# A change to a kernel

A Trainium2 kernel in raw Bass. Each change is traced through the code before it is run; then its result is given, and at the end why.

## The inputs

From the reference program:

~~~python
kernel_name = 'mk_gnn_preln_d1_gnn_r32_729cb2'
~~~

The reference program's inputs, by name, type and shape:

~~~text
x: float32 [3125, 160]
src: int32 [50000]
dst: int32 [50000]
edge_attr_4: float32 [50000, 4]
node_vec1: float32 [3125, 1]
L0_gnn_wm000: float32 [64, 1, 64]
L0_gnn_wm011: float32 [64, 1, 32]
L0_gnn_wm101: float32 [32, 1, 32]
L0_gnn_wm110: float32 [32, 1, 64]
L0_gnn_lm0: float32 [64, 64]
L0_gnn_lm1: float32 [32, 32]
L0_gnn_wu000: float32 [64, 64, 64]
L0_gnn_wu011: float32 [64, 32, 32]
L0_gnn_wu101: float32 [32, 64, 32]
L0_gnn_wu110: float32 [32, 32, 64]
L0_gnn_lu0: float32 [64, 64]
L0_gnn_lu1: float32 [32, 32]
~~~

## The kernel

This version passes the check below. Parts that the changes do not touch are left out, as marked.

~~~python
from contextlib import ExitStack
import numpy as np
import concourse.bass as bass
from concourse import mybir
def gnn_layer(nc, x, src, dst, edge_attr, wm000, wm011, wm101, wm110, lm0, lm1,
              wu000, wu011, wu101, wu110, lu0, lu1, out):
    f32, i32 = mybir.dt.float32, mybir.dt.int32
    ALU, ACT, AX = mybir.AluOpType, mybir.ActivationFunctionType, mybir.AxisListType
    N, D = x.shape
    E = src.shape[0]
    M0, M1 = lm0.shape[0], lm1.shape[0]
    V = 3 * M1
    P = 128
    NB = 25
    B = N // NB
    assert B * NB == N and B <= P and M0 + V == D
    NS = -(-NB // 2)
    REC = 6
    PP, T, W, SPLIT = 121, 16, 8, 2
    HT = T // 2
    LEN = PP * T
    assert (LEN + NS * (W - 1)) // W <= SPLIT * P
    NL = -(-E // LEN)
    EC = NL * T
    NHL = 2 * NL
# ... lines 26 to 30 left out
    NLP = NL + NL % 2
# ... lines 32 to 35 left out
    GT = 2
    GWIN = GT * P // W
    WINDOWS = min(NL * ((LEN + NS * (W - 1)) // W), (E + NL * NS * (W - 1)) // W)
    NG = (WINDOWS + NS * (GWIN - 1)) // GWIN
    NT = NG * GT
    DUMP = NG * GWIN
    NROW = DUMP + NL * SPLIT * P
    NJ = -(-NG // P)
    NSLOT = 8
    NPART = 2
    AHEAD = 2
    ZB, ZS, ZH, TW = D, 2 * D, 2 * D + M1, 2 * D + M1 + V
    ZW = TW + V
    GW = D + M1
# ... lines 50 to 57 left out
    TQ = 4
    HC = 16
    VA = M0 - 2 * HC
    VF = 16
    NTC = C0 - HC
    UL = P // M1
# ... lines 64 to 69 stand in the diff
    h_dram = nc.dram_tensor("h_dram", (N, D), f32, kind="Internal").ap()
    h0t_dram = nc.dram_tensor("h0t_dram", (NB, M0, B), f32, kind="Internal").ap()
    h1t_dram = nc.dram_tensor("h1t_dram", (NB, M1, 3, B), f32, kind="Internal").ap()
    rec_dram = nc.dram_tensor("rec_dram", (NROW, WREC), f32, kind="Internal").ap()
    gblk_dram = nc.dram_tensor("gblk_dram", (NJ, P), i32, kind="Internal").ap()
    SPLITS = ((0, 112), (112, B))
    ctx = ExitStack()
    with ctx:
        def sb(name, shape, dt=f32):
            return ctx.enter_context(nc.sbuf_tensor(name, shape, dt))
        def sem(name):
            return ctx.enter_context(nc.semaphore(name))
        hx_sb = sb("hx_sb", [B, NB, D])
        ident = sb("ident", [P, P])
        gblk_i = sb("gblk_i", [P, NJ * P], i32)
        s = {n: sem(n) for n in (
            "nodes_loaded", "src_loaded", "dst_loaded", "attrs_loaded", "zero_sent", "pads_set",
# ... lines 87 to 95 stand in the diff
        h_sb = eb("h_sb", [B, NB, D])
        src_i = eb("src_i", [PP, EC], i32)
        dst_i = eb("dst_i", [PP, EC], i32)
# ... lines 99 to 128 left out
        X2 = eb("X2", [PP, NL, 2, NS])
# ... lines 130 to 133 left out
        gsm_i = eb("gsm_i", [P, NJ], i32)
# ... lines 135 to 140 left out
        scattered = [sem(f"scattered{i}") for i in range(RING)]
# ... lines 142 to 150 left out
        qcol = eb("qcol", [P, SPLIT])
        dump = eb("dump", [P, NLP])
        gnum = eb("gnum", [P, NJ])
# ... lines 154 to 161 stand in the diff
        U1 = eb("U1", [V, 3 * V])
        cps = early.enter_context(nc.psum_tensor("count_prefix", [P, 2, 512], f32))
        psH = early.enter_context(nc.psum_tensor("psH", [P, 512], f32))
        psTab = early.enter_context(nc.psum_tensor("psTab", [P, 2, 512], f32))
        tab_stored = [sem(f"tab_stored{i}") for i in range(TABS)]
        n_small = []
        pconst = early.enter_context(nc.psum_tensor("psum_consts", [P, 512], f32))
        iw_ps = pconst[:, 0:P]
        ic_ps = pconst[:, P:P + NCOMBO]
# ... lines 171 to 182 stand in the diff
            @block.sync
            def _(sp):
                sp.wait_ge(s["pads_set"], 1)
                for r0, r1 in ((0, 112), (112, FULL)):
                    sp.dma_start(src_i[r0:r1, :], src[r0 * EC:r1 * EC].rearrange("(p t) -> p t", t=EC)
# ... lines 188 to 191 left out
                for r0, r1 in ((0, 112), (112, FULL)):
                    sp.dma_start(dst_i[r0:r1, :], dst[r0 * EC:r1 * EC].rearrange("(p t) -> p t", t=EC)
                                 ).then_inc(s["dst_loaded"], 16)
                    sp.dma_start(ea[r0:r1, :, :].rearrange("p t c -> p (t c)"),
                                 edge_attr[r0 * EC:r1 * EC, :].rearrange("(p t) c -> p (t c)", t=EC)
# ... lines 197 to 203 left out
                for r0, r1 in SPLITS:
                    sp.dma_start(hx_sb[r0:r1, :, :], xv[r0:r1, :, :]).then_inc(s["nodes_loaded"], 16)
# ... lines 206 to 214 left out
                for k in range(3):
                    rows = slice(k * M1, (k + 1) * M1)
                    for c, of in enumerate((lm1, wm101[:, 0, :], lu1)):
                        load_small(U1[rows, c * V + k * M1:c * V + (k + 1) * M1], of)
                n_small.append(len(small))
                sp.wait_ge(s["consts_made"], 17)
                sp.wait_ge(s["rows_spread"], 1)
                pieces = DUMP * WREC // (P * ZCOL)
# ... lines 223 to 239 stand in the diff
                        sp.dma_start(h1t_dram[b, :, k, :], h1T[k * M1:(k + 1) * M1, slot, :]).then_inc(h0T_stored[slot], 16)
# ... lines 241 to 256 stand in the diff
                pool.memset(src_i[r0:PP, TAIL:EC], NS * 2 * B).then_inc(s["pads_set"], 1)
                pool.memset(dst_i[r0:PP, TAIL:EC], 0).then_inc(s["pads_set"], 1)
                pool.memset(ea[r0:PP, TAIL:EC, :], 0.0).then_inc(s["pads_set"], 1)
# ... lines 260 to 285 left out
                row(zeros[:, :].rearrange("p (r f) -> p r f", f=REC)[:, :, 1], [[1, ZCOL // REC]], 0, ZSTEP
                    ).then_inc(s["rows_spread"], 1)
# ... lines 288 to 291 left out
                pool.tensor_tensor(U1[:, 2 * V:], U1[:, 2 * V:], ident[0:V, 0:V], ALU.add).then_inc(s["U_ready"], 1)
                def add_x(b):
                    pool.wait_ge(s["tab_copied"], b + 1)
                    pool.tensor_tensor(hx_sb[:, b, 0:M0].rearrange("p (i f) -> p i f", i=2),
                                       hx_sb[:, b, 0:M0].rearrange("p (i f) -> p i f", i=2),
                                       tab[:, b % TABS, 2 * D:512].rearrange("p (i f) -> p i f", f=M1)[:, 1:6:4, :],
                                       ALU.add).then_inc(s["x_added"], 1)
                    pool.tensor_tensor(hx_sb[:, b, M0:D].rearrange("p (u k) -> p u k", k=3),
                                       hx_sb[:, b, M0:D].rearrange("p (u k) -> p u k", k=3),
                                       tab[:, b % TABS, 2 * D + M0:3 * D].rearrange("p (k u) -> p u k", k=3),
                                       ALU.add).then_inc(s["x_added"], 1)
                for i in range(NL + LAG):
                    if i % 2 == 1 and i < NL:
# ... lines 305 to 308 left out
                        cs = slice(i * T, (i + 1) * T)
                        recs = recs_of(i).rearrange("p (t c f) -> p t c f", c=NCOMBO, f=REC)
                        pool.tensor_tensor(
                            recs, marks[:, i // 2 % 2, :, :].unsqueeze(3).broadcast_to([PP, T, NCOMBO, REC]),
                            rec[:, cs, None, :].broadcast_to([PP, T, NCOMBO, REC]), ALU.mult
# ... lines 314 to 329 left out
                for r in range(RING):
                    pool.wait_ge(scattered[r], 16 * SPLIT * ((NL - r + RING - 1) // RING))
            @block.scalar
            def _(act):
# ... lines 334 to 341 left out
                for part, c in ((U0[:, 0:M0], 1 / np.sqrt(M0)), (U0[:, M0:2 * M0 + M1], 1 / np.sqrt(FAN_M)),
                                (U0[:, 2 * M0 + M1:], 1 / np.sqrt(M0)), (U1[:, 0:V], 1 / np.sqrt(M1)),
                                (U1[:, V:2 * V], 1 / np.sqrt(FAN_M)), (U1[:, 2 * V:], 1 / np.sqrt(M1))):
                    act.activation(part, part, ACT.Copy, scale=float(c)).then_inc(s["U_scaled"], 1)
                act.wait_ge(s["nodes_loaded"], 32)
                for b in range(NB):
                    act.activation(h_sb[:, b, :], hx_sb[:, b, :], ACT.Copy, accum_out=sums_x[:, 0, b:b + 1]
                                   ).then_inc(s["means_ready"], 1)
                act.wait_ge(s["means_ready"], NB)
                act.activation(nrm[:, 0, :], sums_x[:, 0, :], ACT.Copy, scale=-1.0 / D).then_inc(s["means_ready"], 1)
                act.wait_ge(s["means_ready"], NB + 1)
                for b in range(NB):
                    act.activation(h_sb[:, b, :], hx_sb[:, b, :], ACT.Square, bias=nrm[:, 0, b:b + 1],
                                   accum_out=sums_x[:, 1, b:b + 1]).then_inc(s["squares_ready"], 1)
                act.wait_ge(s["squares_ready"], NB)
                act.wait_ge(s["consts_made"], 18)
# ... lines 358 to 368 stand in the diff
                    slot = b % 2
                    act.wait_ge(s["tab_ready"], b + 1)
# ... lines 371 to 373 left out
                    act.activation(tab[:, b % TABS, :], psTab[0:B, slot, :], ACT.Copy).then_inc(s["tab_copied"], 1)
# ... lines 375 to 386 left out
                def relu(b):
                    act.activation(h_sb[:, b, 0:M0], hx_sb[:, b, 0:M0], ACT.Relu, bias=nrm[:, 3, b:b + 1],
                                   scale=nrm[:, 2, b:b + 1]).then_inc(s["h_ready"], 1)
# ... lines 390 to 401 stand in the diff
                            copy_table(b - 1)
                        copy_turned(b)
                stage_list(NL - 1)
                copy_table(NB - 1)
            @block.tensor
            def _(pe):
                pe.wait_ge(s["consts_made"], 17)
                pe.wait_ge(s["counts_ready"], 1)
                for i in range(2):
                    part = cnt[:, i * HALF_L:(i + 1) * HALF_L, :].rearrange("p l b -> p (l b)")
                    cols = slice(i * 256, i * 256 + HALF_L * NS)
                    pe.matmul(cps[:, 1, cols], ones[0:PP, :], part, start=True, stop=True)
                    last = pe.matmul(cps[0:PP, 0, cols], lower[0:PP, 0:PP], part, start=True, stop=True)
                last.then_inc(s["prefix_ready"], 1)
                def sum_list(i):
# ... lines 417 to 423 left out
                    for t in range(T):
                        last = pe.matmul(psS[0:n, i % 2, 0:P], recs[:, t * n:(t + 1) * n], wins[:, t * P:(t + 1) * P],
                                         start=t == 0, stop=t == T - 1)
                    last.then_inc(s["lists_summed"], 1)
                def turn_block(b):
                    pe.wait_ge(s["h_ready"], 2 * b + 2)
                    if b > 0:
                        pe.wait_ge(s["hT_copied"], 2 * b)
                    pe.transpose(psH[0:V, 128:128 + B], h_sb[:, b, M0:D], ident[0:B, 0:B])
                    pe.transpose(psH[0:M0, 0:B], h_sb[:, b, 0:M0], ident[0:B, 0:B]).then_inc(s["h_turned"], 1)
                def multiply_block(b):
                    slot = b % 2
                    pe.wait_ge(s["hT_copied"], 2 * b + 2)
# ... lines 437 to 443 stand in the diff
                    pe.matmul(to[:, 3 * D:512], h0, U0[:, 3 * M0:], start=True, stop=True)
                    pe.matmul(thirds[:, :, M0:D], h1, U1[:, :].rearrange("p (i f) -> p i f", i=3),
                              start=True, stop=True).then_inc(s["tab_ready"], 1)
# ... lines 447 to 452 left out
                pe.wait_ge(s["ranked"], 1)
                for i in range(NL):
# ... lines 455 to 461 left out
                turn_list(NL - 1)
                multiply_block(NB - 1)
            @block.vector
            def _(dve):
# ... lines 466 to 480 left out
                link(dve.tensor_tensor(OH[:, :, :, :], iota_b[0:PP, None, None, :].broadcast_to([PP, HT, NHL, NS]),
                                       bv.rearrange("p h t -> p t h").unsqueeze(3).broadcast_to([PP, HT, NHL, NS]),
# ... lines 483 to 488 left out
                dve.tensor_tensor(cnt[:, 0:NL, :], c2[:, :, 0, :], c2[:, :, 1, :], ALU.add).then_inc(s["counts_ready"], 1)
# ... lines 490 to 506 left out
                dve.sem_inc(s["ranked"], 1)
# ... lines 508 to 510 left out
                def rank_lists(l0, l1):
                    h0, h1 = 2 * l0, 2 * l1
# ... lines 513 to 526 left out
                def place_windows():
# ... lines 528 to 554 left out
                    dve.sem_inc(s["places_ready"], 1)
# ... lines 556 to 559 left out
                    dve.tensor_scalar(gsm_i[:, :], gsm[:, :, NS], float(NS - 1), None, ALU.min
                                      ).then_inc(s["gblk_ready"], 1)
                def build_list(i):
# ... lines 563 to 568 left out
                    last = dve.tensor_tensor(wins, iw_ps[0:PP, None, :].broadcast_to([PP, T, P]),
                                             winh[:, cs].unsqueeze(2).broadcast_to([PP, T, P]), ALU.is_equal)
                    if i % 2 == 1:
                        last.then_inc(s["lists_built"], 1)
                        return
                    n[0] += 1
                    last.then_inc(s["v"], 1)
# ... lines 576 to 590 left out
                def norms():
                    dve.wait_ge(s["std_ready"], 1)
                    link(dve.reciprocal(nrm[:, 2, :], nrm[:, 1, :]))
                    dve.tensor_tensor(nrm[:, 3, :], nrm[:, 0, :], nrm[:, 2, :], ALU.mult).then_inc(s["norm_ready"], 1)
# ... lines 595 to 605 left out
        def lb(name, shape, dt=f32):
            return ctx.enter_context(nc.sbuf_tensor(name, shape, dt))
# ... lines 608 to 615 left out
        hs_in = [sem("hs_in0"), sem("hs_in1")]
        h0T_in = [sem("h0T_in0"), sem("h0T_in1")]
        hb_in = sem("hb_in")
        h1b_in = [sem("h1b_in0"), sem("h1b_in1")]
# ... lines 620 to 623 left out
        Z = sums.enter_context(nc.sbuf_tensor("Z", [P, NSLOT, GT, ZW], f32))
# ... lines 625 to 628 left out
        gp = sums.enter_context(nc.psum_tensor("G_part", [P, NPART, 512], f32))
        q = {n: sem(n) for n in (
            "numbers_made", "G_zeroed", "G_added", "one_hots", "products", "distances", "G_part_ready",
            "rv_step", "indices_made", "weights_loaded", "weights_scaled")}
        gathered = [sem(f"gathered{i}") for i in range(NSLOT)]
        assert NSLOT % NPART == 0
        LOADS = (0, 4, 16, 40, 80, 130, 180, NG)
        recs_loaded = [sem(f"recs_loaded{i}") for i in range(len(LOADS) - 1)]
# ... lines 637 to 639 left out
        def load_of(g):
            return [c for c in range(len(LOADS) - 1) if LOADS[c] <= g < LOADS[c + 1]][0]
        with sums, nc.Block() as block:
            @block.sync
            def _(sp):
                for c in range(len(LOADS) - 1):
                    g0, g1 = LOADS[c], LOADS[c + 1]
                    sp.dma_start(rec_all[:, g0 * GT:g1 * GT, :].rearrange("p (g j) f -> p g (j f)", j=GT),
                                 slots_of[:, g0:g1, :]).then_inc(recs_loaded[c], 16)
                wl = q["weights_loaded"]
                sp.dma_start(W110[:, :], wm110[:, 0, :]).then_inc(wl, 16)
                for i in range(2):
                    sp.dma_start(W0[i * M0:(i + 1) * M0, 0:HC, :],
                                 wu000[i * HC:(i + 1) * HC].rearrange("u v w -> v u w")).then_inc(wl, 16)
                sp.dma_start(W0[:, HC:C0, :],
                             wu000[2 * HC:M0].rearrange("u v w -> (u v) w").rearrange("(c p) w -> p c w", p=P)
# ... lines 656 to 662 left out
                hv = h_dram.rearrange("(b p) f -> p b f", p=B)
                for i in range(2):
                    sp.dma_start(hb[i * M0:(i + 1) * M0, :, :].rearrange("p u n -> p (u n)")[:, None, :],
                                 h0t_dram[0:1, i * HC:(i + 1) * HC, :].rearrange("b u n -> b (u n)")[None, :, :]
                                 .broadcast_to([M0, 1, HC * B])).then_inc(hb_in, 16)
                for f in range(2):
                    for i in range(UL):
                        sp.dma_start(h1b[i * M1:(i + 1) * M1, f * C1 // 2:(f + 1) * C1 // 2, :, :].rearrange("p c k n -> p (c k n)")[:, None, :],
                                     h1t_dram[0:1, i * C1 + f * C1 // 2:i * C1 + (f + 1) * C1 // 2].rearrange(
                                         "b c k n -> b (c k n)")[None, :, :].broadcast_to([M1, 1, C1 // 2 * 3 * B])
                                     ).then_inc(h1b_in[f], 16)
                for b in range(2):
                    for r0, r1 in SPLITS:
                        sp.dma_start(hs[r0:r1, b, :], hv[r0:r1, b, :]).then_inc(hs_in[b], 16)
# ... lines 677 to 679 left out
            def _(pool):
                pool.iota(nodes[:, :], pattern=[[1, 2 * B]], base=1, channel_multiplier=0,
                          allow_small_or_imprecise_dtypes=True).then_inc(q["numbers_made"], 1)
# ... lines 683 to 689 stand in the diff
                        t = g * GT + j
                        pool.indirect_dma_start(
                            Z[:, slot, j, 0:TW], None, table,
                            bass.IndirectOffsetOnAxis(ap=idx[:, t:t + 1], axis=0)).then_inc(gathered[slot], 16)
            @block.scalar
            def _(act):
                def make_indices(c):
                    act.wait_ge(recs_loaded[c], 16)
                    ts = slice(LOADS[c] * GT, LOADS[c + 1] * GT)
                    act.activation(idx[:, ts], rec_all[:, ts, 1], ACT.Copy).then_inc(q["indices_made"], 1)
# ... lines 700 to 703 left out
                act.wait_ge(q["numbers_made"], 2)
                for g in range(NG):
                    slot, turn = g % NSLOT, g // NSLOT
# ... lines 707 to 713 stand in the diff
                        act.activation(O[:, slot, j, :], nodes[:, :], ACT.Abs, bias=rec_all[:, g * GT + j, 0:1],
                                       scale=-1.0).then_inc(q["distances"], 1)
# ... lines 716 to 730 left out
            def _(pe):
                for g in range(NG):
# ... lines 733 to 737 left out
                    for i in range(2):
                        to = gp[0:B, slot % NPART, i * GW:(i + 1) * GW]
                        for j in range(GT):
                            of = O[:, slot, j, i * B:(i + 1) * B]
                            pe.matmul(to, of, Z[:, slot, j, 0:GW], start=j == 0, stop=False)
                            last = pe.matmul(to[:, M0:D], of, Z[:, slot, j, TW:ZW], start=False, stop=j == GT - 1)
                    last.then_inc(q["G_part_ready"], 1)
            @block.vector
            def _(dve):
                dve.memset(G[:, :, :], 0.0).then_inc(q["G_zeroed"], 1)
                dve.wait_ge(q["G_zeroed"], 1)
                def products(g):
# ... lines 750 to 756 stand in the diff
                    dve.tensor_tensor(zs[:, :, TW:ZW].rearrange("p j (k u) -> p j k u", k=3),
                                      zs[:, :, None, ZS:ZH].broadcast_to([P, GT, 3, M1]), vecs, ALU.mult
                                      ).then_inc(q["products"], 1)
                    for j in range(GT):
                        dve.scalar_tensor_tensor(Z[:, slot, j, 0:D], Z[:, slot, j, ZB:ZS], rec_all[:, g * GT + j, 5:6],
                                                 Z[:, slot, j, 0:D], ALU.mult, ALU.add).then_inc(q["products"], 1)
                    dve.wait_ge(q["rv_step"], g + 1)
                    dve.wait_ge(q["products"], (GT + 2) * g + GT + 1)
                    dve.tensor_reduce(zs[:, :, D:GW], rv[:, h, :, :, :].rearrange("p j k u -> p j u k"), AX.X, ALU.add
                                      ).then_inc(q["products"], 1)
                def add(g, at):
# ... lines 768 to 771 left out
                    dve.tensor_tensor(G[0:B, bass.ds(at, 1), :], G[0:B, bass.ds(at, 1), :],
                                      gp[0:B, part:part + 1, 0:2 * GW], ALU.add).then_inc(q["G_added"], 1)
                for g in range(AHEAD):
                    products(g)
                for g0 in range(0, NG, NSLOT):
                    m = min(NSLOT, NG - g0)
                    at = nc.values_load_multi_w_load_instructions(
                        gblk_i[0:1, g0:g0 + m], engines=[mybir.EngineType.DVE], min_val=0, max_val=NS - 1,
                        skip_runtime_bounds_check_because="VectorE made it as a count, clamped to NS - 1")[1]
# ... lines 781 to 785 left out
        def ub(name, shape):
            return up.enter_context(nc.sbuf_tensor(name, shape, f32))
        Gs = ub("Gs", [B, 2, GW])
        G_nodes = G[:, :, :].rearrange("p s (i f) -> p (s i) f", i=2)
        vT = ub("vT", [M1, 2, B])
        a1s = ub("a1_repeated", [B, 2, 3, P])
        a_sb = ub("agg", [B, 2, D])
        a00 = ub("a00", [B, 2, 2, M0])
        a0T = ub("a0T", [P, 2, B])
        pairsT = ub("pairsT", [P, 2, HC, B])
# ... lines 796 to 798 left out
        PT = ub("PT", [P, 2, TQ, B])
        sumT = ub("sumT", [P, 2, B])
        fold = ub("fold", [P, M0])
        prod = ub("prod", [B, 2, 3, M1, 2, M1])
        vsum = ub("vsum", [B, 2, 3, M1])
        res = ub("res", [B, 2, D])
        psA = up.enter_context(nc.psum_tensor("psA", [P, 2, 512], f32))
        psO = up.enter_context(nc.psum_tensor("psO", [P, 2, 512], f32))
        psT = up.enter_context(nc.psum_tensor("psT", [P, 2, 512], f32))
        psP = up.enter_context(nc.psum_tensor("psP", [P, 2, 512], f32))
        u = {n: sem(n) for n in (
            "block_staged", "preparing", "prepared", "T_ready", "T_used", "kinds_added", "vsum_ready", "scalars_ready", "vectors_ready", "pairs_by_vector", "pairs_by_pool", "rows_paired",
            "chunks_transposed", "chunks_copied", "chunks_summed", "res_stored",
            "loads_begun", "fold_made", "sums_copied", "out0_ready",
# ... lines 813 to 816 left out
        stored = [sem("stored0"), sem("stored1")]
# ... lines 818 to 840 left out
        def has(b):
            return not isinstance(b, int) or b < NB
        def pairs_free(b):
            return 1 if isinstance(b, int) and b == 0 else b * NQ - NQ + 2
        def vectors(a, slot):
            return a[:, slot, M0:D].rearrange("p (k u) -> p k u", k=3)
        with up, nc.Block() as block:
            @block.scalar
            def _(act):
                act.sem_inc(u["chunks_copied"], 2)
                act.sem_inc(u["prepared"], 1)
                act.sem_inc(u["rows_paired"], VF)
                def stage(b, slot):
                    act.activation(Gs[:, slot, :], G_nodes[0:B, bass.ds(b, 1), :].rearrange("p b f -> p (b f)"),
                                   ACT.Copy).then_inc(u["block_staged"], 1)
                    act.activation(a1s[:, slot, :, :].rearrange("p k (i v) -> p k i v", v=M1),
                                   G_nodes[0:B, bass.ds(b, 1), M0:D].rearrange("p b (k v) -> p (b k) v", v=M1)
                                   .unsqueeze(2).broadcast_to([B, 3, UL, M1]), ACT.Copy).then_inc(u["block_staged"], 1)
                def prepare(b, slot, part):
                    act.wait_ge(u["preparing"], 3 * b + 1 + part)
# ... lines 861 to 867 stand in the diff
                    elif part == 1:
                        copy(a_sb[:, slot, :], psA[0:B, 0, 0:D])
                        copy(a00[:, slot, :, :], psA[0:B, 0, None, 0:M0].broadcast_to([B, 2, M0]))
                    else:
                        copy(a0T[:, slot, :], psA[:, 1, 0:B])
                def pair(b, slot, r):
                    row = 2 * HC + r
# ... lines 875 to 881 left out
                def step(b, slot, nxt):
                    for c in range(NQ):
# ... lines 884 to 891 left out
                        if c == GT_AT - 1 and has(b + 2):
                            stage(b + 2, slot)
                        if c == GT_AT and has(b + 2):
# ... lines 895 to 899 left out
                for i in range(2):
                    half = slice(i * M0, (i + 1) * M0)
# ... lines 902 to 910 left out
            def _(pe):
                pe.sem_inc(u["chunks_summed"], 2)
                idn = ident[0:B, 0:B]
                def prepare(b, slot, part):
# ... lines 915 to 921 stand in the diff
                        pe.wait_ge(u["prepared"], NPREP * b + 2)
                        pe.matmul(psA[0:B, 0, 0:D], idn, Gs[:, slot, 0:D], start=True, stop=False)
# ... lines 924 to 929 stand in the diff
                    if not isinstance(b, int) or b > 0 or i > 0:
                        pe.wait_ge(u["T_used"], 4 * b + 2 * i)
                    pe.wait_ge(u["prepared"], NPREP * b + 6)
                    pe.wait_ge(h0T_in[slot], (b - slot) * 8 + 16)
                    outs = HM * M1 // 2
                    for part in range(2):
                        cols = slice(part * outs, (part + 1) * outs)
                        for kind in (1, 0):
                            rows = slice(0, M0) if kind else slice(M0, P)
                            of = a0T if kind else h0T_u
                            last = pe.matmul(psT[0:B, kind, cols], of[rows, slot, :],
                                             W1[rows, i * HM + part * HM // 2:i * HM + (part + 1) * HM // 2, :]
                                             .rearrange("p w u -> p (w u)"), start=True, stop=True)
                    last.then_inc(u["T_ready"], 1)
# ... lines 944 to 947 left out
                def step(b, slot):
                    nxt = b + 1 if has(b + 1) else None
                    pe.wait_ge(u["pairs_by_vector"], b + 1)
                    pe.wait_ge(u["scalars_ready"], b + 1)
                    chunks = iter(range(NSUM))
                    def sum_chunk(pairs_T, ch):
                        turn = next(chunks)
                        half = slice(turn % 2 * M0, (turn % 2 + 1) * M0)
                        return pe.matmul(psO[half, slot, 0:B], W0[:, ch, :], pairs_T,
                                         start=turn < 2, stop=turn >= NSUM - 2)
                    for c in range(NQ + 1):
                        if c < NQ:
                            pe.wait_ge(u["chunks_copied"], b * NQ + c + 1)
                            if isinstance(b, int) and b == 0 and 2 * TQ * c >= VA - VF:
                                pe.wait_ge(u["first_rows_paired"], 1)
                            else:
                                pe.wait_ge(u["rows_paired"], VA * b + 2 * TQ * (c + 1) + VF * (isinstance(b, int) and b == 0))
                            for m in range(TQ):
                                ch = c * TQ + m
                                last = pe.transpose(psP[:, c % 2, m * B:(m + 1) * B],
                                                    pairs[:, slot, ch * P:(ch + 1) * P], idn)
                            last.then_inc(u["chunks_transposed"], 1)
                        if c == AGG_AT and nxt is not None:
                            prepare(nxt, 1 - slot, 1)
# ... lines 972 to 978 stand in the diff
                        if nxt is not None and c == FIRST_AT:
                            products(nxt, 1 - slot, 0)
                        for ch in range(HC * c // (NQ + 1), HC * (c + 1) // (NQ + 1)):
# ... lines 982 to 985 left out
                        if c == 1 and (not isinstance(b, int) or b > 0):
                            fold_sums(b - 1, 1 - slot)
                        if c > 0:
                            pe.wait_ge(u["chunks_copied"], b * NQ + c + 2)
                            for m in range(TQ):
                                last = sum_chunk(PT[:, (c - 1) % 2, m, :], HC + (c - 1) * TQ + m)
                            last.then_inc(u["chunks_summed"], 1)
# ... lines 993 to 999 stand in the diff
                fold_sums(NB - 1, (NB - 1) % 2)
            @block.gpsimd
            def _(pool):
                def make_pairs(b, slot):
                    pool.wait_ge(u["prepared"], NPREP * b + 3)
                    for f in range(2):
                        pool.wait_ge(h1b_in[f], b * 64 + 64)
                        if f == 0:
                            pool.wait_ge(u["chunks_summed"], pairs_free(b))
                        cs = slice(f * C1 // 2, (f + 1) * C1 // 2)
                        pool.tensor_tensor(qT[:, slot, cs, :, :].rearrange("p c k n -> p c (k n)"),
                                           h1b[:, cs, :, :].rearrange("p c k n -> p c (k n)"),
                                           a1r[:, slot, None, :, :].rearrange("p c k n -> p c (k n)").broadcast_to([P, C1 // 2, 3 * B]),
# ... lines 1013 to 1024 stand in the diff
                                       ).then_inc(u["vectors_ready"], 1)
                def step(b, slot):
                    last = isinstance(b, int) and b == NB - 1
                    if not last:
                        make_pairs(b + 1, 1 - slot)
                    if not isinstance(b, int) or b > 1:
# ... lines 1031 to 1033 left out
                make_pairs(0, 0)
# ... lines 1035 to 1039 left out
            def _(dve):
                dve.sem_inc(u["scalars_ready"], 2)
                def make_pairs(b, slot):
                    dve.wait_ge(u["prepared"], NPREP * b + 6)
# ... lines 1044 to 1050 stand in the diff
                    ws = slice(i * HM, (i + 1) * HM)
                    for kind in (1, 0):
# ... lines 1053 to 1059 stand in the diff
                            psT[0:B, kind, :].rearrange("p (w c) -> p w c", c=M1)[:, None, :, :].broadcast_to(
                                [B, 3, HM, M1]),
# ... lines 1062 to 1068 stand in the diff
                    dve.wait_ge(u["res_stored"], b + 1)
                    dve.tensor_tensor(res[:, slot, None, 0:M0], psO[0:B, slot, None, P:P + M0], hx_sb[:, at, 0:M0], ALU.add
                                      ).then_inc(u["scalars_ready"], 1)
# ... lines 1072 to 1083 stand in the diff
                                  hs[:, 0, M0 - VF:M0].unsqueeze(2).broadcast_to([B, VF, M0]),
                                  a_sb[:, 0, None, 0:M0].broadcast_to([B, VF, M0]), ALU.mult
                                  ).then_inc(u["first_rows_paired"], 1)
# ... lines 1087 to 1091 left out
            def _(sp):
                sp.sem_inc(u["res_stored"], 2)
                def load_hb(b):
                    for i in range(2):
                        rows = h0t_dram[bass.ds(b, 1), i * HC:(i + 1) * HC, :].rearrange("b u n -> b (u n)")
                        sp.dma_start(hb[i * M0:(i + 1) * M0, :, :].rearrange("p u n -> p (u n)")[:, None, :],
                                     rows[None, :, :].broadcast_to([M0, 1, HC * B])).then_inc(hb_in, 16)
                def load_h1b(b, f):
                    for i in range(UL):
                        rows = h1t_dram[bass.ds(b, 1), i * C1 + f * C1 // 2:i * C1 + (f + 1) * C1 // 2].rearrange("b c k n -> b (c k n)")
                        sp.dma_start(h1b[i * M1:(i + 1) * M1, f * C1 // 2:(f + 1) * C1 // 2, :, :].rearrange("p c k n -> p (c k n)")[:, None, :],
                                     rows[None, :, :].broadcast_to([M1, 1, C1 // 2 * 3 * B])).then_inc(h1b_in[f], 16)
                def load_h(b, slot):
                    for r0, r1 in SPLITS:
                        sp.dma_start(hs[r0:r1, slot, None, :],
                                     h_dram.rearrange("(b p) f -> p b f", p=B)[r0:r1, bass.ds(b, 1), :]
# ... lines 1108 to 1111 left out
                def store(b, slot):
                    sp.wait_ge(u["scalars_ready"], b + 3)
                    sp.sem_inc(u["loads_begun"], 1)
                    sp.wait_ge(u["vectors_ready"], b + 1)
# ... lines 1116 to 1121 stand in the diff
                    if has(b + 2):
                        for f in range(2):
# ... lines 1124 to 1142 stand in the diff
                sp.wait_ge(u["pairs_by_vector"], 1)
                load_hb(1)
                step(0, 0)
                from_third(sp, step)
                store(NB - 2, (NB - 2) % 2)
                store(NB - 1, (NB - 1) % 2)
# ... lines 1149 to 1166 left out
~~~

## The check

Each version is built for the chip and then run in the instruction-level simulator with its race detector on. The run must end, and the outputs must be finite and agree with the reference within bounds. A version can fail by a data race, a semaphore race, a deadlock, NaN or inf, wrong values, a read of memory that it has not written, or a refusal by the build. The simulator fills memory that was never written with NaN and refuses most reads of bytes that still belong to an earlier tile. The race detector takes semaphore waits and drains, with what follows from them, as order. Queue order serves between TensorE's matmuls and transposes, except in the row-tile case below; on another engine it does not order a compute instruction's write after an earlier compute instruction's read, whatever the distance. It also counts as data races, when nothing orders them, two engines on one PSUM bank and 32-partition quadrant, reads included; two matmuls from different row tiles of one tiling mode into one bank and quadrant; and two Pool instructions in which different Q7 cores both read or both write the same 16 partitions, the cores being counted from each operand's start partition. A wait on an engine's compute instruction covers its earlier compute instructions. Most reads of SBUF or PSUM bytes last written under another tensor's name are refused, padding included.

## Change 1, to the kernel above

~~~diff
--- before.py
+++ after.py
@@ -64,6 +64,7 @@
     QC = 3 * C1
     NSUM = HC + QC + NTC
     HM = M1 // 2
+    WP = M1 - 4
     NQ = NTC // TQ
     assert 2 * M0 == P and NQ * TQ == NTC and VA % (2 * TQ) == 0 and VF % (2 * TQ) == 0
     table = nc.dram_tensor("table", (N, TW), f32, kind="Internal").ap()
@@ -87,9 +88,10 @@
             "consts_made", "psum_consts", "v", "blocks_ready",
             "counts_ready", "prefix_ready", "rec_made", "places_ready",
             "lists_built", "combos_marked", "products_by_pool_built", "lists_summed", "sums_copied_out", "lists_turned", "lists_staged", "means_ready", "squares_ready", "std_ready",
-            "norm_ready", "h_ready", "h_stored", "gblk_ready", "gblk_stored", "gblk_loaded", "ranked", "rows_spread",
+            "norm_ready", "h_ready", "h_stored", "vectors_stored", "gblk_ready", "gblk_stored", "gblk_loaded", "ranked", "rows_spread",
             "U_zeroed", "U_loaded", "U_scaled", "U_ready", "h_turned", "hT_copied", "tab_ready", "tab_copied", "x_added")}
-        h0T_stored = [sem(f"h0T_stored{i}") for i in range(2)]
+        TURNS = 4
+        h0T_stored = [sem(f"h0T_stored{i}") for i in range(TURNS)]
         early = ExitStack()
         def eb(name, shape, dt=f32):
             return early.enter_context(nc.sbuf_tensor(name, shape, dt))
@@ -154,8 +156,8 @@
         sums_x = eb("sums_x", [B, 2, NB])
         eps = eb("eps", [B, 1])
         nrm = eb("nrm", [B, 4, NB])
-        hT = eb("hT", [M0, 2, B])
-        h1T = eb("h1T", [V, 2, B])
+        hT = eb("hT", [M0, TURNS, B])
+        h1T = eb("h1T", [V, TURNS, B])
         TABS = 4
         tab = eb("tab", [B, TABS, 512])
         U0 = eb("U0", [M0, 3 * M0 + M1])
@@ -171,12 +173,16 @@
         MASK0 = 256
         mask_ps = pconst[:, MASK0:MASK0 + T * NCOMBO]
         psS = early.enter_context(nc.psum_tensor("list_sums", [P, 2, 512], f32))
-        FIRST_RELU = 1
+        FIRST_RELUS = 4
+        FIRST_TURNS = (1, 6)
         def relus_after(i):
-            return [b for b in range(NB) if FIRST_RELU + b // 2 == i]
+            return [b for b in range(FIRST_RELUS, NB) if (b - FIRST_RELUS) // 2 == i]
         BOUNDS = (0, 6, 13, 20, NL)
         def turned_after(i):
-            return [b for b in range(NB) if 2 + b * (NL - 2) // NB == i]
+            if i < 2:
+                return list(range(FIRST_TURNS[0] * i, FIRST_TURNS[i]))
+            rest = NB - FIRST_TURNS[1]
+            return [FIRST_TURNS[1] + k for k in range(rest) if 2 + k * (NL - 3) // rest == i]
         def added_after(i):
             return [b - 1 for b in turned_after(i - 2) if b > 0]
         with early, nc.Block() as block:
@@ -223,17 +229,14 @@
                 sp.dma_start(rec_dram[0:DUMP, :].rearrange("t c -> (t c)").rearrange(
                     "(p r f) -> p r f", p=P, f=ZCOL),
                     zeros[:, None, :].broadcast_to([P, pieces, ZCOL])).then_inc(s["zero_sent"], 16)
-                sp.wait_ge(s["gblk_ready"], 1)
-                sp.dma_start(gblk_dram.rearrange("j p -> p j"), gsm_i[:, :], allow_slow_non_contiguous=True
-                             ).then_inc(s["gblk_stored"], 16)
-                sp.wait_ge(s["gblk_stored"], 16)
-                sp.dma_start(gblk_i[0:1, :], gblk_dram.rearrange("j p -> (j p)").rearrange("(o n) -> o n", o=1)
-                             ).then_inc(s["gblk_loaded"], 16)
-                sp.wait_ge(s["gblk_loaded"], 16)
                 hv = h_dram.rearrange("(b p) f -> p b f", p=B)
                 tv = table.rearrange("(b p) f -> p b f", p=B)
                 for b in range(NB):
-                    slot = b % 2
+                    slot = b % TURNS
+                    sp.wait_ge(s["h_ready"], 2 * b + 2)
+                    for r0, r1 in SPLITS:
+                        sp.dma_start(hv[r0:r1, b, :], h_sb[r0:r1, b, :]).then_inc(s["h_stored"], 16)
+                        sp.dma_start(tv[r0:r1, b, ZH:TW], h_sb[r0:r1, b, M0:D]).then_inc(s["vectors_stored"], 16)
                     sp.wait_ge(s["hT_copied"], 2 * b + 2)
                     sp.dma_start(h0t_dram[b, :, :], hT[:, slot, :]).then_inc(h0T_stored[slot], 16)
                     for k in range(3):
@@ -241,16 +244,21 @@
                     sp.wait_ge(s["tab_copied"], b + 1)
                     for r0, r1 in SPLITS:
                         sp.dma_start(tv[r0:r1, b, 0:ZH], tab[r0:r1, b % TABS, 0:ZH]).then_inc(tab_stored[b % TABS], 16)
-                    if b == 12:
-                        sp.wait_ge(s["h_ready"], 2 * NB)
-                        for r0, r1 in SPLITS:
-                            sp.dma_start(hv[r0:r1, :, :], h_sb[r0:r1, :, :]).then_inc(s["h_stored"], 16)
-                            sp.dma_start(tv[r0:r1, :, ZH:TW], h_sb[r0:r1, :, M0:D]).then_inc(s["h_stored"], 16)
-                sp.wait_ge(s["h_stored"], 64)
+                    if b == 13:
+                        sp.wait_ge(s["gblk_ready"], 1)
+                        sp.dma_start(gblk_dram.rearrange("j p -> p j"), gsm_i[:, :], allow_slow_non_contiguous=True
+                                     ).then_inc(s["gblk_stored"], 16)
+                    if b == 15:
+                        sp.wait_ge(s["gblk_stored"], 16)
+                        sp.dma_start(gblk_i[0:1, :], gblk_dram.rearrange("j p -> (j p)").rearrange("(o n) -> o n", o=1)
+                                     ).then_inc(s["gblk_loaded"], 16)
+                sp.wait_ge(s["gblk_loaded"], 16)
+                sp.wait_ge(s["h_stored"], 32 * NB)
+                sp.wait_ge(s["vectors_stored"], 32 * NB)
                 for i in range(TABS):
                     sp.wait_ge(tab_stored[i], 32 * ((NB + TABS - 1 - i) // TABS))
-                for i in range(2):
-                    sp.wait_ge(h0T_stored[i], 64 * ((NB + 1 - i) // 2))
+                for i in range(TURNS):
+                    sp.wait_ge(h0T_stored[i], 64 * ((NB + TURNS - 1 - i) // TURNS))
             @block.gpsimd
             def _(pool):
                 r0 = FULL // 32 * 32
@@ -358,11 +366,11 @@
                 act.activation(nrm[:, 1, :], sums_x[:, 1, :], ACT.Sqrt, bias=eps[:, 0:1], scale=1.0 / D
                                ).then_inc(s["std_ready"], 1)
                 def copy_turned(b):
-                    slot = b % 2
+                    slot = b % TURNS
                     act.wait_ge(s["h_turned"], b + 1)
-                    if b >= 2:
-                        act.wait_ge(s["tab_ready"], b - 1)
-                        act.wait_ge(h0T_stored[slot], 64 * (b // 2))
+                    if b >= TURNS:
+                        act.wait_ge(s["tab_ready"], b - TURNS + 1)
+                        act.wait_ge(h0T_stored[slot], 64 * (b // TURNS))
                     act.activation(hT[:, slot, :], psH[0:M0, 0:B], ACT.Copy).then_inc(s["hT_copied"], 1)
                     act.activation(h1T[:, slot, :], psH[0:V, 128:128 + B], ACT.Copy).then_inc(s["hT_copied"], 1)
                 def copy_table(b):
@@ -390,12 +398,14 @@
                     act.activation(h_sb[:, b, M0:D].rearrange("p (k u) -> p u k", k=3),
                                    hx_sb[:, b, M0:D].rearrange("p (u k) -> p u k", k=3), ACT.Relu,
                                    bias=nrm[:, 3, b:b + 1], scale=nrm[:, 2, b:b + 1]).then_inc(s["h_ready"], 1)
+                act.wait_ge(s["norm_ready"], 1)
+                for b in range(FIRST_RELUS):
+                    relu(b)
                 for i in range(NL):
                     copy_sums(i)
                     if i > 0:
                         stage_list(i - 1)
                     for b in relus_after(i):
-                        act.wait_ge(s["norm_ready"], 1)
                         relu(b)
                     for b in turned_after(i):
                         if b > 0:
@@ -437,7 +447,7 @@
                     pe.wait_ge(s["U_ready"], 2)
                     if b >= 2:
                         pe.wait_ge(s["tab_copied"], b - 1)
-                    h0, h1, to = hT[:, slot, :], h1T[:, slot, :], psTab[0:B, slot, :]
+                    h0, h1, to = hT[:, b % TURNS, :], h1T[:, b % TURNS, :], psTab[0:B, slot, :]
                     thirds = to[:, 0:3 * D].rearrange("p (i f) -> p i f", i=3)
                     pe.matmul(thirds[:, :, 0:M0], h0, U0[:, 0:3 * M0].rearrange("p (i f) -> p i f", i=3),
                               start=True, stop=True)
@@ -683,7 +693,8 @@
                 pool.memset(one[:, :], 1.0).then_inc(q["numbers_made"], 1)
                 for g in range(NG):
                     slot, turn = g % NSLOT, g // NSLOT
-                    pool.wait_ge(q["indices_made"], load_of(g) + 1)
+                    if g in LOADS:
+                        pool.wait_ge(q["indices_made"], load_of(g) + 1)
                     if turn > 0:
                         pool.wait_ge(q["G_part_ready"], g - NSLOT + 1)
                     for j in range(GT):
@@ -707,7 +718,8 @@
                     for c in range(2, len(LOADS) - 1):
                         if g + 10 == LOADS[c]:
                             make_indices(c)
-                    act.wait_ge(recs_loaded[load_of(g)], 16)
+                    if g in LOADS:
+                        act.wait_ge(recs_loaded[load_of(g)], 16)
                     if turn > 0:
                         act.wait_ge(q["G_part_ready"], g - NSLOT + 1)
                     for j in range(GT):
@@ -750,7 +762,8 @@
                     slot, turn, h = g % NSLOT, g // NSLOT, g % 2
                     zs = Z[:, slot, :, :]
                     vecs = rec_all[:, g * GT:(g + 1) * GT, 2:5].unsqueeze(3).broadcast_to([P, GT, 3, M1])
-                    dve.wait_ge(recs_loaded[load_of(g)], 16)
+                    if g in LOADS:
+                        dve.wait_ge(recs_loaded[load_of(g)], 16)
                     dve.wait_ge(gathered[slot], 16 * GT * (turn + 1))
                     dve.tensor_tensor(rv[:, h, :, :, :], zs[:, :, ZH:TW].rearrange("p j (k u) -> p j k u", k=3),
                                       vecs, ALU.mult).then_inc(q["rv_step"], 1)
@@ -861,7 +874,7 @@
                     def copy(dst, of):
                         act.activation(dst, of, ACT.Copy).then_inc(u["prepared"], 1)
                     if part == 0:
-                        copy(vT[:, slot, :], psA[0:M1, 1, 0:B])
+                        copy(vT[:, slot, :], psA[0:M1, 0, 256:256 + B])
                         if not isinstance(b, int) or b > 1:
                             act.wait_ge(u["pairs_by_pool"], 2 * b - 2)
                         copy(a1r[:, slot, :, :].rearrange("p k n -> p (k n)"), psA[:, 1, P:P + 3 * B])
@@ -915,7 +928,7 @@
                     if part == 0:
                         pe.wait_ge(u["block_staged"], 2 * b + 2)
                         pe.wait_ge(u["prepared"], NPREP * b + 1)
-                        pe.transpose(psA[0:M1, 1, 0:B], Gs[:, slot, D:GW], idn)
+                        pe.transpose(psA[0:M1, 0, 256:256 + B], Gs[:, slot, D:GW], idn)
                         for k in range(3):
                             last = pe.transpose(psA[:, 1, P + k * B:P + (k + 1) * B], a1s[:, slot, k, :], idn)
                     elif part == 1:
@@ -924,6 +937,8 @@
                         last = pe.matmul(psA[0:B, 0, 0:M0], vT[:, slot, :], W110[:, :], start=False, stop=True)
                     else:
                         pe.wait_ge(u["prepared"], NPREP * b + 5)
+                        if not isinstance(b, int) or b > 0:
+                            pe.wait_ge(u["pairs_by_vector"], b)
                         last = pe.transpose(psA[:, 1, 0:B], a00[:, slot, :, :].rearrange("p i v -> p (i v)"), idn)
                     last.then_inc(u["preparing"], 1)
                 def products(b, slot, i):
@@ -972,7 +987,6 @@
                         if c == A0T_AT and nxt is not None:
                             prepare(nxt, 1 - slot, 2)
                         if c == GT_AT and has(b + 2):
-                            pe.wait_ge(u["pairs_by_vector"], b + 2)
                             prepare(b + 2, slot, 0)
                         if c == SECOND_AT:
                             products(b, slot, 1)
@@ -993,7 +1007,6 @@
                 for part in range(3):
                     prepare(0, 0, part)
                 products(0, 0, 0)
-                pe.wait_ge(u["pairs_by_vector"], 1)
                 prepare(1, 1, 0)
                 pe.wait_ge(u["fold_made"], 2)
                 from_second(pe, step)
@@ -1013,12 +1026,12 @@
                                            ALU.mult).then_inc(u["pairs_by_pool"], 1)
                 def add_kinds(b, slot, i):
                     pool.wait_ge(u["T_used"], 4 * b + 2 * i + 2)
-                    ws = slice(i * HM, (i + 1) * HM)
+                    ws = slice(HM, WP) if i else slice(0, HM)
                     pool.tensor_tensor(prod[:, slot, :, ws, 0, :], prod[:, slot, :, ws, 0, :], prod[:, slot, :, ws, 1, :], ALU.add
                                        ).then_inc(u["kinds_added"], 1)
                 def finish_vectors(b, slot):
                     pool.wait_ge(u["res_stored"], b + 1)
-                    pool.wait_ge(u["vsum_ready"], b + 1)
+                    pool.wait_ge(u["vsum_ready"], 2 * b + 2)
                     pool.tensor_tensor(res[:, slot, None, M0:D].rearrange("p b (u k) -> p b u k", k=3),
                                        vsum[:, slot, :, :].rearrange("p k u -> p u k")[:, None, :, :],
                                        hx_sb[:, bass.ds(b, 1), M0:D].rearrange("p b (u k) -> p b u k", k=3), ALU.add
@@ -1044,7 +1057,7 @@
                     dve.wait_ge(hb_in, b * 32 + 32)
                     dve.wait_ge(u["chunks_summed"], pairs_free(b))
                     dve.tensor_tensor(pairsT[:, slot, :, :], hb[:, :, :],
-                                      psA[:, 1, None, 0:B].broadcast_to([P, HC, B]),
+                                      a0T[:, slot, None, :].broadcast_to([P, HC, B]),
                                       ALU.mult).then_inc(u["pairs_by_vector"], 1)
                 def vector_products(b, slot, i):
                     dve.wait_ge(u["T_ready"], 2 * b + i + 1)
@@ -1053,7 +1066,7 @@
                         if kind:
                             dve.wait_ge(hs_in[slot], (b - slot) * 16 + 32)
                             if not isinstance(b, int) or b > 1:
-                                dve.wait_ge(u["vsum_ready"], b - 1)
+                                dve.wait_ge(u["vsum_ready"], 2 * b - 2)
                         of = vectors(hs if kind else a_sb, slot)
                         dve.tensor_tensor(
                             prod[:, slot, :, ws, kind, :],
@@ -1062,7 +1075,14 @@
                             of.unsqueeze(2).broadcast_to([B, 3, HM, M1]), ALU.mult).then_inc(u["T_used"], 1)
                 def vector_sums(b, slot):
                     dve.wait_ge(u["kinds_added"], 2 * b + 2)
-                    dve.tensor_reduce(vsum[:, slot, :, :], prod[:, slot, :, :, 0, :], AX.X, ALU.add).then_inc(u["vsum_ready"], 1)
+                    dve.tensor_reduce(vsum[:, slot, :, 0:WP], prod[:, slot, :, 0:WP, 0, :], AX.X, ALU.add).then_inc(u["vsum_ready"], 1)
+                def own_sums(b, slot):
+                    dve.wait_ge(u["T_used"], 4 * b + 4)
+                    if not isinstance(b, int) or b > 1:
+                        dve.wait_ge(u["vectors_ready"], b - 1)
+                    dve.tensor_reduce(vsum[:, slot, :, WP:M1],
+                                      prod[:, slot, :, WP:M1, :, :].rearrange("p k w i c -> p k w (i c)"),
+                                      AX.X, ALU.add).then_inc(u["vsum_ready"], 1)
                 def finish(b, slot):
                     at = bass.ds(b, 1)
                     dve.wait_ge(u["out0_ready"], b + 1)
@@ -1072,12 +1092,13 @@
                 def step(b, slot):
                     last = isinstance(b, int) and b == NB - 1
                     vector_products(b, slot, 0)
-                    if not last:
-                        make_pairs(b + 1, 1 - slot)
-                    vector_products(b, slot, 1)
                     if not isinstance(b, int) or b > 0:
                         vector_sums(b - 1, 1 - slot)
                         finish(b - 1, 1 - slot)
+                    vector_products(b, slot, 1)
+                    own_sums(b, slot)
+                    if not last:
+                        make_pairs(b + 1, 1 - slot)
                 make_pairs(0, 0)
                 dve.wait_ge(hs_in[0], 32)
                 dve.tensor_tensor(pairs[:, 0, (VA - VF) * M0:VA * M0].rearrange("p (u v) -> p u v", v=M0),
@@ -1116,6 +1137,7 @@
                     sp.sem_inc(u["loads_begun"], 1)
                     for r0, r1 in SPLITS:
                         sp.dma_start(out_v[r0:r1, bass.ds(b, 1), :], res[r0:r1, slot, None, :]).then_inc(stored[slot], 16)
+                def stored_block(b, slot):
                     sp.wait_ge(stored[slot], (b - slot) * 16 + 32)
                     sp.sem_inc(u["res_stored"], 1)
                 def step(b, slot):
@@ -1124,19 +1146,22 @@
                             sp.wait_ge(u["pairs_by_pool"], 2 * b + 3 + f)
                             sp.sem_inc(u["loads_begun"], 1)
                             load_h1b(b + 2, f)
-                        sp.wait_ge(u["pairs_by_vector"], b + 2)
-                        sp.sem_inc(u["loads_begun"], 1)
-                        load_hb(b + 2)
                         sp.wait_ge(u["T_ready"], 2 * b + 2)
                         sp.sem_inc(u["loads_begun"], 1)
                         load_h0T(b + 2, slot)
+                    if not isinstance(b, int) or b > 1:
+                        store(b - 2, slot)
+                    if has(b + 2):
                         sp.wait_ge(u["rows_paired"], b * VA + VA)
                         sp.sem_inc(u["loads_begun"], 1)
                         sp.wait_ge(u["T_used"], 4 * b + 3)
                         sp.sem_inc(u["loads_begun"], 1)
                         load_h(b + 2, slot)
+                        sp.wait_ge(u["pairs_by_vector"], b + 2)
+                        sp.sem_inc(u["loads_begun"], 1)
+                        load_hb(b + 2)
                     if not isinstance(b, int) or b > 1:
-                        store(b - 2, slot)
+                        stored_block(b - 2, slot)
                 for f in range(2):
                     sp.wait_ge(u["pairs_by_pool"], 1 + f)
                     load_h1b(1, f)
~~~

### Trace

1. Hunks in order.
- WP = M1 - 4.
- Semaphore vectors_stored is added; h0T_stored, hT and h1T go from 2 turns to TURNS = 4.
- FIRST_RELUS, FIRST_TURNS, relus_after and turned_after are redefined; added_after is kept.
- SP drops the early gblk transfer, stores h per block, and sends gblk at b == 13 and b == 15.
- copy_turned and multiply_block index by TURNS; the norm_ready wait and four relus move ahead of the list loop.
- Waits on indices_made and recs_loaded run only if g in LOADS.
- The vT transpose moves from psA bank 1 to bank 0, columns 256 on; PE waits on pairs_by_vector move.
- add_kinds stops at WP, own_sums is new, and vsum_ready counts two per block.
- DVE make_pairs reads a0T instead of PSUM; the DVE step is reordered.
- SP splits store into store and stored_block, and moves load_hb.

2. Sizes. 2*M0 == P gives M0 = 64. U0 has 3*M0+M1 columns and `to[:, 3*D:512]` takes the last M1, so 512-3D = M1 with D = 64+3*M1; hence M1 = 32, D = 160, WP = 28, HM = 16. SPLITS puts B between 113 and 128.

3. Turn ring. copy_turned(4) writes slot 0 after `tab_ready` ≥ 1 (multiply_block(0) done) and `h0T_stored[0]` ≥ 64 (16 + 3·16). copy_turned(24) asks tab_ready ≥ 21 and 64·6, with blocks 0,4,..,20 as the six earlier users. multiply_block reads b % TURNS. The final waits ask 64·7 for slot 0 and 64·6 for the others. The counts agree.

4. Relu against turn. Blocks 0-3 precede the loop and 4,5 come at i = 0, so block 5, turned at i = 1, has its h. Block 24 has relu at i = 10 and a later turn. SP waits `h_ready` ≥ 2b+2 before each h store; 32*NB matches both counters. The table columns ZH:TW and 0:ZH are disjoint.

5. turned_after runs by hand on Act: i = 0 gives range(0,1) = [0]; i = 1 gives range(1,6) = [1..5]; from i = 2, blocks 6..24 follow, the last below NL. All 25 occur once. Does its other caller stay in that domain? `added_after(i)` calls turned_after(i - 2), and Pool runs `for i in range(NL + LAG)` from 0. At i = 0 the argument is -2: FIRST_TURNS[-2] = 1, range(-2,1), and the filter b > 0 leaves nothing. At i = 1 the argument is -1: FIRST_TURNS[-1] = 6, range(-1,6), filtered to 1..5, so the result is [0,1,2,3,4]. At i = 3 the argument is 1, and the result is [0,1,2,3,4] again. The old function gave nothing for arguments below 2.

6. Consequence, if Pool asks added_after(1). add_x(0..4) runs at i = 1, waiting up to `tab_copied` ≥ 5; Act reaches copy_table(4) at its own i = 1. Then add_x(0..4) is issued again at i = 3. The repeated add_x(1) waits only tab_copied ≥ 2 and reads tab slot 1. copy_table(5) writes slot 1 in Act's i = 2 (block 6 is turned there), and its reuse guard, if it counts x_added, has already been met by the first round. No printed wait orders that write with the repeated read. Values would be wrong as well, since hx_sb gets the table twice. The call's own lines (314 to 329) are left out, so a guard that skips i < 2 cannot be excluded; the printed loop has none.

7. Related question: copy_table(4), in Act's i = 1, reuses slot 0 with TABS = 4 and so must follow add_x(0). If that add came only at Pool's i = 3 behind a scatter needing stage_list(1), which Act issues at i = 2, the two would block. LAG and the scatter lines are left out, so this stays open.

8. `if g in LOADS` waits. Pool, Act and DVE each go through g in rising order; the wait at 0, 4, 16, 40... holds for later g on the same engine. Closed.

9. psA. vT uses bank 0 columns 256 to 383 at most; the aggregate uses 0:160. NPREP is 5 by the copies (2+2+1). Part 0 waits prepared ≥ 5b+1, meaning all copies of earlier blocks are done, so no Act read of either bank is open. Part 1 waits 5b+2, so vT is copied before its first matmul. The PSUM page of the Trainium skill says first_mm clears bits over the bank and not data; the group of part 1 is contiguous, so the transpose cannot split it.

10. a0T. DVE waits prepared ≥ 5b+6, which is exactly the a0T copy. Its rewrite two blocks later follows part 2, where PE waits pairs_by_vector ≥ b, which covers the read of block b-2. With DVE no longer reading psA, the removed waits guarded nothing else there. Closed by those lines.

11. vsum. The order is own(0) = 1, sums(0) = 2, own(1) = 3, sums(1) = 4; so 2b+2 means both for block b, and the prod reuse wait 2b-2 covers block b-2. add_kinds touches w 0..27 while own_sums reads 28..31, which are disjoint. `vectors_ready` ≥ b-1 protects vsum against finish_vectors(b-2). The reduce over (i c) merges contiguous strides.

12. DVE order. vp(b,1) now follows finish(b-1), which needs fold_sums(b-1) at PE c == 1. PE products(nxt, 0) needs T_used 4(b+1), so FIRST_AT must exceed 1; its value is left out, though it must follow A0T_AT. finish(b-1) needs res_stored ≥ b, from SP step b-1, whose last wait is make_pairs(b), already issued in DVE step b-1. No cycle appears.

13. SP tail: the two last stores no longer wait for completion in printed lines. finish(24) needs res_stored 25, that is 23 stored blocks, reached by stored_block(22). What follows the stores is left out.

14. Weighing. Most of the rewrite is counted correctly. The weak place is added_after(1), which the negative index turns into a second list of blocks 0..4. The likeliest first failure is an unordered tab access by the repeated add_x against copy_table(5), ahead of the wrong sums. A hidden guard on i would let the version pass; a deadlock through copy_table(4) is a lesser possibility.

Verdict before the run: it fails with a data race (chance of passing: 40 in 100).

### Result

The version passed the check.

## Why change 1 passed

A near version failed with a data race:

~~~text
PsumBankConflict: PSUM bank conflict (core 0): PE WRITE(psA) and the earlier DVE READ(psA) both use PSUM bank 1, partitions 0-31, and nothing orders them: the earlier instruction is DVE instruction #1470 and engine PE is only synchronized with DVE instructions through #1469.
Prior Instruction I-12972 : DVE TensorTensor wait:S[chunks_summed]>=1 out=[dt.float32@pairsT_set:[[4000, 128], [1, 2000]]] in=[dt.float32@hb_set:[[2000, 128], [1, 2000]], dt.float32@psA_set+512:[[1024, 128], [0, 16], [1, 125]]] op=AluOpType.mult  update:S[pairs_by_vector]++1
[cut]
~~~

From that version to this one:

~~~diff
--- before.py
+++ after.py
@@ -1058,5 +1058,5 @@
                     dve.wait_ge(u["chunks_summed"], pairs_free(b))
                     dve.tensor_tensor(pairsT[:, slot, :, :], hb[:, :, :],
-                                      psA[:, 1, None, 0:B].broadcast_to([P, HC, B]),
+                                      a0T[:, slot, None, :].broadcast_to([P, HC, B]),
                                       ALU.mult).then_inc(u["pairs_by_vector"], 1)
                 def vector_products(b, slot, i):
~~~

The risky place is PSUM bank 1 of `psA`. The change deletes `pe.wait_ge(u["pairs_by_vector"], 1)` before `prepare(1, 1, 0)` and the `b + 2` wait before `prepare(b + 2, slot, 0)`, whose transposes into `psA[:, 1, P + k * B:P + (k + 1) * B]` share the bank with `psA[:, 1, 0:B]`.

In the near version DVE `make_pairs` still read that bank. The message shows exactly such a read, DVE #1470 with `wait:S[chunks_summed]>=1`, which is `make_pairs(0, 0)`, with PE synchronized only through #1469. The PE write is cut off; likely it is a transpose of `prepare(1, 1, 0)`. The columns differ, but the rule, in the message and on the PSUM page alike, goes by bank and quadrant, not by address.

The passing version reads `a0T[:, slot, None, :]` in SBUF. In the printed lines bank 1 is then read only by Act's copies, and `pe.wait_ge(u["prepared"], NPREP * b + 1)` covers them: for b = 1 it asks 6, the initial 1 plus five copies.

`a0T` itself is protected by `NPREP * b + 6` before the read. Before the rewrite, the added `pe.wait_ge(u["pairs_by_vector"], b)` puts the DVE reads of blocks up to b - 1 ahead of the transpose that Act's copy follows.

On a chip. No chip run of this version is shown, and a pass in the simulator leaves that open.

The trace in hindsight. The case that step 6 draws did not occur, and step 14 built the forecast on it. The arithmetic, done in step 5, is right: `range(FIRST_TURNS[0] * i, FIRST_TURNS[i])` at i = -1 gives `added_after(1)` = [0, 1, 2, 3, 4], equal to `added_after(3)`. Step 5 then took it that Pool calls `added_after` at i = 0 and i = 1, inferring this from `for i in range(NL + LAG)`. No printed line makes that call. The pass shows that this double addition does not take effect; which line keeps it away is not printed. Step 6 admitted the gap, yet the forecast treated the unseen call as the likelier case.

What could be settled about `psA` and `a0T` from the printed code was settled in steps 9 and 10: the `prepared` count, the move to `a0T`, and the wait before its rewrite. Those pointed to a pass. Step 7's deadlock is likewise not in the passing version, and steps 6 and 7 suppose opposite times for the first additions, i = 1 and i = 3. Step 12 has a small slip: the last wait of an SP step is not the one on `pairs_by_vector` but the one on `stored[slot]` in `stored_block`, for a DMA that the same step has already issued, so its finding of no cycle is unchanged.

To carry over. When a PE wait on a PSUM reader is removed, list every remaining reader of that bank and quadrant, whatever its columns, and find the wait that orders each; then check the reuse of the SBUF copy that replaced the read. An odd helper value at an argument that no printed call passes is an open question, not a finding.
